# A change to a kernel

A Trainium2 kernel in raw Bass. Each change is traced through the code before it is run; then its result is given, and at the end why.

## The inputs

The reference program's inputs, by name, type and shape:

~~~text
x: float32 [64, 32, 512]
itok_B_0_15: int32 [64]
itok_Bx16_0_63: int32 [64, 16]
itok_B_207_1644: int32 [64]
itok_B_0_7: int32 [64]
L0_cond_weights: float32 [16, 32, 32]
L0_ffn_qweight: int32 [64, 512]
L0_ffn_qzeros: int32 [4, 64]
L0_ffn_scales: float16 [4, 512]
L0_ffn_bias: float16 [512]
L1_cond_Wq: float32 [4096, 512]
L1_cond_Wk: float32 [1024, 512]
L1_cond_Wv: float32 [1024, 512]
L1_cond_Wo: float32 [512, 4096]
L1_cond_q_norm_w: float32 [128]
L1_cond_k_norm_w: float32 [128]
L1_cond_k_cache: float32 [64, 32, 8, 128]
L1_cond_v_cache: float32 [64, 32, 8, 128]
L1_ffn_W_up: float32 [512, 512]
L1_ffn_gate_w: float32 [4, 512]
L1_ffn_expert_bias: float32 [4]
L1_ffn_lora_A: float32 [4, 8, 512]
L1_ffn_lora_B: float32 [4, 512, 8]
L2_cond_W: float32 [512, 512]
L2_cond_lora_A: float32 [16, 512, 16]
L2_cond_lora_B: float32 [16, 16, 512]
L2_ffn_w1q: float32 [1376, 128]
L2_ffn_a1: float32 [2, 512]
L2_ffn_b1: float32 [1376, 2]
L2_ffn_w3q: float32 [1376, 128]
L2_ffn_a3: float32 [2, 512]
L2_ffn_b3: float32 [1376, 2]
L2_ffn_w2q: float32 [512, 344]
L2_ffn_a2: float32 [2, 1376]
L2_ffn_b2: float32 [512, 2]
L3_cond_W: float32 [512, 512]
L3_cond_Wr: float32 [8, 512]
L3_cond_A: float32 [8, 16, 512]
L3_cond_B: float32 [8, 512, 16]
L3_ffn_qweight_t: int8 [512, 512]
L3_ffn_wscale: float32 [512]
L3_ffn_bias: float32 [512]
~~~

## The kernel

This version passes the check below. Parts that the changes do not touch are left out, as marked.

~~~python
from contextlib import ExitStack
import numpy as np
import concourse.bass as bass
from concourse import mybir
F32 = mybir.dt.float32
BF16 = mybir.dt.bfloat16
F16 = mybir.dt.float16
I32 = mybir.dt.int32
U32 = mybir.dt.uint32
ALU = mybir.AluOpType
ACT = mybir.ActivationFunctionType
AX = mybir.AxisListType
P = 128
B, S, HID = 64, 32, 512
TOK = B * S
KC = HID // P
GB = P // S
GROUPS = B // GB
D = 128
HQ, HK = 32, 8
REP = HQ // HK
HALVES = 2
HKH, HQH = HK // HALVES, HQ // HALVES
HT = HQH + HKH
PAGES, PSIZE, NPP = 64, 32, 16
L = NPP * PSIZE
LC = L // P
KEYS = L + S
ROUNDS = HALVES * GROUPS
UNITS = GB * HKH
# ... lines 31 to 39 stand in the diff
    v_row = sb("v_row", [P, GB, LC], U32)
    xT = sb("xT", [P, KC, P], F32)
    tab = sb("tab", [P, 4, D], F32)
    raw = sb("raw", [P, HT, D], F32)
    v_raw = sb("v_raw", [P, HKH * D], F32)
    sq = sb("sq", [P, 2, 512], F32)
    ss = sb("ss", [P, HT], F32)
# ... lines 47 to 53 stand in the diff
    mask = sb("mask", [P, GB, L], BF16)
    zero = sb("zero", [P, S], F32)
    s_new = sb("s_new", [P, 2, HKH, S], F32)
    nmax_new = sb("nmax_new", [P, 2], F32)
    s_sb = sb("s_sb", [P, 2, KEYS], F32)
    nmax = sb("nmax", [P, 2], F32)
    rsum = sb("rsum", [P, 2], F32)
    rinv = sb("rinv", [P, 2], F32)
# ... lines 62 to 78 stand in the diff
    dma_v = [sem(f"dma_v{i}") for i in range(2)]
    dma_y = sem("dma_y")
    projected, raw_copied, squared, summed = (sem(n) for n in ("projected", "raw_copied", "squared", "summed"))
    rstd_step, rope_step, half_made = sem("rstd_step"), sem("rope_step"), sem("half_made")
# ... lines 83 to 93 stand in the diff
            e.wait_ge(s, n)
    def rounds(e, body):
        body(0)
        with e.Fori(1, ROUNDS - 1) as r:
            body(r)
        body(ROUNDS - 1)
    last = lambda r: isinstance(r, int) and r == ROUNDS - 1
    first = lambda r: isinstance(r, int) and r == 0
    with nc.Block() as block:
        @block.sync
        def _(e):
            e.dma_start(bt[:, :], A["block_table"]).then_inc(dma_bt, 16)
            e.wait_ge(dma_bt, 16)
            def body(r, half, g):
                for b in range(GB):
                    if b == 1:
                        wait(e, weighed, UNITS * r)
# ... lines 111 to 117 stand in the diff
                        e.dma_start(k_sb[:, b % 2, j, :, :], A["kT"][bass.ds(page * HALVES + half, 1), :, :, :].rearrange("a d h s -> (a d) h s")).then_inc(dma_k[b % 2], 16)
                if not first(r):
                    e.wait_ge(y_copied, r)
                    e.dma_start(y_d[bass.ds(r - 1, 1), :, :].rearrange("a p n -> (a p) n"), y_sb[:, :]).then_inc(dma_y, 16)
            body(0, 0, 0)
            with e.Fori(1, GROUPS) as g:
                body(g, 0, g)
            with e.Fori(0, GROUPS) as g:
                body(g + GROUPS, 1, g)
            e.wait_ge(y_copied, ROUNDS)
            e.dma_start(y_d[ROUNDS - 1, :, :], y_sb[:, :]).then_inc(dma_y, 16)
            e.wait_ge(dma_y, 16 * ROUNDS)
# ... lines 130 to 136 stand in the diff
            def load_rows(r):
                if not first(r):
                    for i in range(2):
                        e.wait_ge(dma_v[i], 16 * LC * 2 * r)
                e.tensor_copy(v_row[:, :, :], v_rows[:, bass.ds(r * (GB * LC), GB * LC)].rearrange("p (b c) -> p b c", b=GB)).then_inc(rows_ready, 1)
                e.wait_ge(rows_ready, r + 1)
            def load_v(r, b):
                wait(e, weighed, UNITS * r + HKH * (b - 1))
                e.sem_inc(passed, 1)
                for c in range(LC):
# ... lines 147 to 259 stand in the diff
                wait(e, masked, n - 1)
                e.matmul(ps_s[u % 2][:, :], qT[:, h, b, :, :].rearrange("p r s -> p (r s)"), k_sb[:, b % 2, :, h, :],
# ... lines 262 to 353 stand in the diff
                             ps_oT[:, :].rearrange("p (h s) -> p h s", h=REP), ACT.Copy).then_inc(o_copied, 1)
            def copy_y(r):
                e.wait_ge(wo_done, r + 1)
                wait(e, dma_y, 16 * r)
                e.activation(y_sb[:, :], ps_t[0][:, :], ACT.Copy).then_inc(y_copied, 1)
            def body(r):
                for t in range(NQT):
                    e.wait_ge(q_turned, NQT * r + t + 1)
# ... lines 362 to 370 stand in the diff
                if not first(r):
# ... lines 372 to 386 stand in the diff
            copy_y(ROUNDS - 1)
# ... lines 388 to 405 stand in the diff
                e.sem_inc(passed, 1)
                e.tensor_tensor_reduce(out=s_sb[:, u % 2, L:KEYS], in0=s_new[:, b % 2, h, :], in1=zero[:, :], scale=-SCALE, scalar=3e38,
                                       op0=ALU.add, op1=ALU.min, accum_out=nmax_new[:, u % 2:u % 2 + 1]).then_inc(new_ready, 1)
                e.wait_ge(scored, n + 1)
                e.wait_ge(new_ready, n + 1)
                e.sem_inc(passed, 1)
# ... lines 412 to 447 stand in the diff
                sums(0, t)
            rounds(e, body)
MAGIC = 12582912.0
PI = float(np.pi)
C1, C2 = 6.28125, 0.0019350051879882812
# ... lines 453 to 459 stand in the diff
    zz = sb("zz", [P, KC, HID], I32)
    diff = sb("diff", [P, KC, HID], F32)
    sc = sb("sc", [P, KC, HID], F16)
    wd = sb("wd", [P, KC, HID], F16)
    bias = sb("bias", [P, HID], F16)
    cond = sb("cond", [1, B], I32)
    bd = sb("bd", [P, GROUPS, P], F32)
    posi = sb("posi", [P, GROUPS], I32)
    posf = sb("posf", [P, GROUPS], F32)
    offs = sb("offs", [P, 1], F32)
    invf = sb("invf", [P, D // 2], F32)
    w4 = sb("w4", [P, 4, D], F32)
    ang = sb("ang", [P, GROUPS, D // 2], F32)
    kk = sb("kk", [P, GROUPS, D // 2], F32)
    aa = sb("aa", [P, GROUPS, D // 2], F32)
    sn = sb("sn", [P, GROUPS, D // 2], F32)
    cs = sb("cs", [P, GROUPS, D // 2], F32)
    ns = sb("ns", [P, GROUPS, D // 2], F32)
    tabs = sb("tabs", [P, GROUPS, 4, D], F32)
    btx = sb("btx", [P, HALVES, B * LC], I32)
# ... lines 480 to 487 left out
    ps_y = [pb(f"ps_y{i}", [P, KC, P], F32) for i in range(2)]
    ps_f = [pb(f"ps_f{i}", [P, HID], F32) for i in range(2)]
    ps_x = [pb(f"ps_x{i}", [P, KC, P], F32) for i in range(2)]
    dma_q, dma_c, dma_t = sem("a_dma_q"), sem("a_dma_c"), sem("a_dma_t")
    dma_x = [sem(f"a_dma_x{i}") for i in range(2)]
    out_x = [sem(f"a_out_x{i}") for i in range(2)]
    out_xT = [sem(f"a_out_xT{i}") for i in range(2)]
    out_tab, dma_bd, bd_zero = sem("a_out_tab"), sem("a_dma_bd"), sem("a_bd_zero")
    chain, deq, ang_ready, trig, tab_ready = (sem(n) for n in ("a_chain", "a_dequantised", "a_angles", "a_trig", "a_tables"))
    mixed, mix_copied, ffn_done, half_ready, sum_ready, x1_ready, x1_turned, x1T_copied, rounded = (sem(n) for n in (
# ... lines 498 to 505 left out
    def wait(e, s, n):
        if not isinstance(n, int) or n > 0:
            e.wait_ge(s, n)
    with nc.Block() as block:
        @block.sync
        def _(e):
            e.dma_start(cond[:, :], A["cond0"]).then_inc(dma_c, 16)
            for to, of in ((sh, "shifts"), (qw, "qweight_w"), (qz, "qzeros_w"), (sc, "scales_w"), (bias, "bias0_w")):
                e.dma_start(to[:], A[of]).then_inc(dma_q, 16)
            e.dma_start(xa[:, 0, :], A["x_w"][0]).then_inc(dma_x[0], 16)
            e.wait_ge(dma_c, 16)
            e.wait_ge(bd_zero, 1)
            with e.Fori(0, GROUPS) as g:
                for b in range(GB):
                    c = e.value_load(cond[0:1, bass.ds(g * GB + b, 1)], min_val=0, max_val=STATES - 1)
                    e.dma_start(bd[S * b:S * b + S, bass.ds(g, 1), S * b:S * b + S].rearrange("p a n -> p (a n)"),
                                A["cond_w"][bass.ds(c, 1), :, :].rearrange("a c d -> (a c) d")).then_inc(dma_bd, 16)
            def store_xT(g, i):
                e.wait_ge(x1T_copied, g + 1)
                e.dma_start(x1T_d[bass.ds(g, 1), :, :, :].rearrange("a p k n -> (a p) k n"), x1T[:, i, :, :]).then_inc(out_xT[i], 16)
            def body(g, i, k):
                if not (isinstance(g, int) and g == GROUPS - 1):
                    wait(e, x1_ready, g)
                    n = k if i == 0 else k + 1
                    e.dma_start(xa[:, 1 - i, :], A["x_w"][bass.ds(g + 1, 1), :, :].rearrange("a p n -> (a p) n")).then_inc(dma_x[1 - i], 16)
                e.wait_ge(x1_ready, g + 1)
                e.dma_start(x1_d[bass.ds(g, 1), :, :].rearrange("a p n -> (a p) n"), x1[:, i, :]).then_inc(out_x[i], 16)
                if not (isinstance(g, int) and g == 0):
                    store_xT(g - 1, 1 - i)
            groups(e, body)
            store_xT(GROUPS - 1, 1)
            for i in range(2):
                e.wait_ge(out_x[i], 16 * (GROUPS // 2))
                e.wait_ge(out_xT[i], 16 * (GROUPS // 2))
        @block.gpsimd
        def _(e):
# ... lines 542 to 547 stand in the diff
        @block.tensor
        def _(e):
            e.wait_ge(dma_bd, 16 * B)
            def mix(g, i, k):
                e.wait_ge(dma_x[i], 16 * (k + 1))
                wait(e, mix_copied, g - 1)
                for c in range(KC):
                    m = e.matmul(ps_y[i][:, c, :], xa[:, i, c * P:(c + 1) * P], bd[:, bass.ds(g, 1), :].rearrange("p a n -> p (a n)"), start=True, stop=True)
                m.then_inc(mixed, 1)
            def ffn(g, i):
                e.wait_ge(mix_copied, g + 1)
                wait(e, half_ready, g - 1)
# ... lines 560 to 562 left out
            def turn(g, i):
                e.wait_ge(x1_ready, g + 1)
                wait(e, x1T_copied, g - 1)
                for c in range(KC):
                    m = e.transpose(ps_x[i][:, c, :], x1[:, i, c * P:(c + 1) * P], ident[:, :])
# ... lines 568 to 570 left out
            def body(g, i, k):
                if not (isinstance(g, int) and g == GROUPS - 1):
                    mix(g + 1, 1 - i, k if i == 0 else k + 1)
                ffn(g, i)
                if not (isinstance(g, int) and g == 0):
                    turn(g - 1, 1 - i)
# ... lines 577 to 579 left out
        def _(e):
# ... lines 581 to 583 left out
            def mix_copy(g, i):
                e.wait_ge(mixed, g + 1)
                wait(e, ffn_done, g - 1)
                e.activation(yT[:, i, :, :], ps_y[i][:, :, :], ACT.Copy).then_inc(mix_copied, 1)
            def turn_copy(g, i, k):
                e.wait_ge(x1_turned, g + 1)
                wait(e, out_xT[i], 16 * k)
                e.activation(x1T[:, i, :, :], ps_x[i][:, :, :], ACT.Copy).then_inc(x1T_copied, 1)
            mix_copy(0, 0)
            def body(g, i, k):
                if not (isinstance(g, int) and g == GROUPS - 1):
                    mix_copy(g + 1, 1 - i)
                if not (isinstance(g, int) and g == 0):
                    turn_copy(g - 1, 1 - i, k - 1 if i == 0 else k)
# ... lines 598 to 600 left out
        def _(e):
            done = [0]
            def step(ins):
                done[0] += 1
                ins.then_inc(chain, 1)
                e.wait_ge(chain, done[0])
# ... lines 607 to 613 left out
            e.tensor_tensor(wd[:], diff[:], sc[:], ALU.mult).then_inc(deq, 1)
# ... lines 615 to 617 left out
            HD = D // 2
# ... lines 619 to 632 left out
            for s in (0, 2):
                for h in range(2):
                    at = slice(h * HD, h * HD + HD)
                    e.tensor_tensor(tabs[:, :, s, at], cs[:], w4[:, s, at].unsqueeze(1).broadcast_to([P, GROUPS, HD]), ALU.mult).then_inc(tab_ready, 1)
                    e.tensor_tensor(tabs[:, :, s + 1, at], (ns if h == 0 else sn)[:], w4[:, s + 1, at].unsqueeze(1).broadcast_to([P, GROUPS, HD]), ALU.mult).then_inc(tab_ready, 1)
            def body(g, i, k):
                e.wait_ge(ffn_done, g + 1)
                e.tensor_copy(f16[:, i, :], ps_f[i][:, :]).then_inc(half_ready, 1)
                e.wait_ge(half_ready, g + 1)
                e.tensor_tensor(s16[:, i, :], f16[:, i, :], bias[:], ALU.add).then_inc(sum_ready, 1)
                e.wait_ge(sum_ready, g + 1)
                wait(e, out_x[i], 16 * k)
                wait(e, x1_turned, g - 1)
                e.tensor_tensor(x1[:, i, :], xa[:, i, :], s16[:, i, :], ALU.add).then_inc(x1_ready, 1)
# ... lines 647 to 650 left out
HC = HF // 4
# ... lines 652 to 655 left out
BF = mybir.dt.bfloat16
# ... lines 657 to 660 left out
def tail(nc, sb, pb, sem, A, x1_d, y_d, out_d, ident):
# ... lines 662 to 697 left out
    xT = two("xT", [P, KC, P])
# ... lines 699 to 717 left out
    qf, qb, qT = two("qf", [P, HID]), two("qb", [P, HID], BF), two("qT", [P, KC, P], BF)
    bank = [[pb(f"c_ps{p}{i}", [P, 512], F32) for i in range(4)] for p in range(2)]
# ... lines 720 to 735 left out
    with nc.Block() as block:
        @block.sync
        def _(e):
# ... lines 739 to 756 left out
            def body(k):
                for p in range(2):
                    if not (isinstance(k, int) and k == I_STEPS - 1):
                        e.wait_ge(event["c_done"], 2 * k + p + 1)
                        load(k + 1, p)
                for p in range(2):
                    e.wait_ge(event["out_ready"], 2 * k + p + 1)
                    e.dma_start(out_d[bass.ds(2 * k + p, 1), :, :].rearrange("a p n -> (a p) n"), outb[p][:, :]).then_inc(stored[p], 16)
# ... lines 765 to 770 left out
        def _(e):
# ... lines 772 to 782 left out
            with e.Fori(0, I_STEPS) as k:
# ... lines 784 to 816 left out
                for j in range(4):
                    at = slice(j * HC, (j + 1) * HC)
# ... lines 819 to 860 left out
        def _(e):
# ... lines 862 to 864 left out
            with e.Fori(0, I_STEPS) as k:
# ... lines 866 to 884 left out
                for p in both:
                    e.wait_ge(event["us_turned"], 2 * k + p + 1)
                    e.activation(usT[p][:, 0:2, :], four(bank[p][0])[:, 0:2, :], ACT.Copy)
                    e.activation(usT[p][0:UCH[2][1], 2, :], four(bank[p][0])[0:UCH[2][1], 2, :], ACT.Copy).then_inc(event["usT_copied"], 1)
# ... lines 889 to 899 left out
        def _(e):
# ... lines 901 to 909 left out
            with e.Fori(0, I_STEPS) as k:
                done = [0]
                def step(ins):
                    done[0] += 1
                    ins.then_inc(chain, 1)
                    e.wait_ge(chain, CH * k + done[0])
                    e.sem_inc(passed, 1)
                both = (0, 1)
                for p in both:
                    e.wait_ge(dma_y[p], 16 * (k + 1))
                    e.wait_ge(dma_yb[p], 16 * (k + 1))
                    e.tensor_tensor(a[p][:, :], a[p][:, :], yin[p][:, :], ALU.add).then_inc(event["a_sum"], 1)
                for p in both:
# ... lines 923 to 928 left out
                    e.tensor_tensor(zm[p][:, :].rearrange("p (e r) -> p e r", e=E1), bank[p][2][:, E1:E1 + E1 * R1].rearrange("p (e r) -> p e r", e=E1),
                                    oh[p][:, 0:E1].unsqueeze(2).broadcast_to([P, E1, R1]), ALU.mult).then_inc(event["z_masked"], 1)
                for p in both:
                    e.wait_ge(event["delta"], 2 * k + p + 1)
                    e.wait_ge(dma_x1[p], 16 * (k + 1))
                    e.tensor_tensor(x2[p][:, :], x1[p][:, :], bank[p][1][:, :], ALU.add).then_inc(event["x2_ready"], 1)
                for p in both:
                    e.wait_ge(event["xr_done"], 2 * k + p + 1)
                    e.tensor_tensor(xrm[p][:, :], bank[p][2][0:GB * R2, 0:P], bmask[:, :], ALU.mult).then_inc(event["xr_masked"], 1)
                for p in both:
                    e.wait_ge(event["cT_copied"], 2 * k + p + 1)
                    e.tensor_reduce(sT[p][:, :], xT[p][:, :, :].rearrange("p k n -> p n k"), AX.X, ALU.add).then_inc(event["s_summed"], 1)
                for p in both:
                    e.wait_ge(event["t_done"], 2 * k + p + 1)
                    e.tensor_scalar(t13[p][:, :], bank[p][2][:, 0:2 * LR], 0.5, None, ALU.mult).then_inc(event["t_copied"], 1)
                for j in range(4):
                    for p in both:
                        e.wait_ge(silued, 8 * k + 2 * j + p + 1)
                        e.tensor_tensor(u[p][:, j * HC:(j + 1) * HC], sg[p][:, j % 2, :], bank[p][2 * (j % 2) + 1][:, 0:HC], ALU.mult).then_inc(multiplied, 1)
                for p in both:
# ... lines 949 to 954 left out
                    e.tensor_scalar(us[p][:, HC:UX], tt2[p][:, :], 0.5, None, ALU.mult).then_inc(event["u_summed"], 1)
                for p in both:
                    e.wait_ge(event["x3_done"], 2 * k + p + 1)
                    e.tensor_tensor(x3[p][:, :], x2[p][:, :], bank[p][1][:, :], ALU.add).then_inc(event["x3_ready"], 1)
# ... lines 959 to 966 left out
                for p in both:
# ... lines 968 to 974 left out
                    e.tensor_scalar(gx[p][:, :, :], oh[p][:, :].unsqueeze(2).broadcast_to([P, E3, R3]), 2.0, None, ALU.mult).then_inc(event["g_ready"], 1)
                for p in both:
                    e.wait_ge(event["g_copied"], 2 * k + p + 1)
                    e.tensor_tensor(hg[p][:, :], bank[p][3][:, 0:P], gT[p][:, :], ALU.mult).then_inc(event["hg_ready"], 1)
                for p in both:
# ... lines 980 to 984 left out
                    step(e.tensor_scalar(qf[p][:, :], cc[p][:, :], inv[p][:, 0:1], MAGIC_R, ALU.mult, ALU.add))
                    step(e.tensor_scalar(qf[p][:, :], qf[p][:, :], -MAGIC_R, QMAX, ALU.add, ALU.min))
                    e.tensor_scalar(qb[p][:, :], qf[p][:, :], -QMAX, None, ALU.max).then_inc(event["q_ready"], 1)
                for p in both:
                    e.wait_ge(event["d_done"], 2 * k + p + 1)
                    step(e.tensor_scalar(qf[p][:, :], bank[p][1][:, :], isc[p][:, 0:1], None, ALU.mult))
                    step(e.tensor_tensor(qf[p][:, :], qf[p][:, :], wsc[:, :], ALU.mult))
                    step(e.tensor_tensor(qf[p][:, :], qf[p][:, :], bias3[:, :], ALU.add))
                    e.wait_ge(stored[p], 16 * (k + 1))
                    e.tensor_tensor(outb[p][:, :], qf[p][:, :], x3[p][:, :], ALU.add).then_inc(event["out_ready"], 1)
                assert done[0] == CH, done
def program(nc, A, out):
    x1_d = nc.dram_tensor("x1_scratch", (GROUPS, P, HID), F32, kind="Internal").ap()
    x1T_d = nc.dram_tensor("x1T_scratch", (GROUPS, P, KC, P), F32, kind="Internal").ap()
    tab_d = nc.dram_tensor("rope_scratch", (GROUPS, P, 4, D), F32, kind="Internal").ap()
    y_d = nc.dram_tensor("y_scratch", (ROUNDS, P, HID), F32, kind="Internal").ap()
    def tools(ctx):
        return (lambda n, s, d: ctx.enter_context(nc.sbuf_tensor(n, s, d)),
                lambda n, s, d: ctx.enter_context(nc.psum_tensor(n, s, d)))
    with ExitStack() as whole:
        sem = lambda n: whole.enter_context(nc.semaphore(n))
        sb, _ = tools(whole)
        ident = sb("ident_sb", [P, P], F32)
        iota = sb("iota_sb", [P, L], F32)
        seqf = sb("seqf", [P, HALVES * B], F32)
        v_rows = sb("v_rows", [P, HALVES * B * LC], U32)
        dma_const = sem("dma_const")
        with nc.Block() as block:
            @block.sync
            def _(e):
# ... lines 1015 to 1026 stand in the diff
def chunks(m):
    k, n = m.shape
    return m.reshape(k // P, P, n).transpose(1, 0, 2)
def rows(v, n=P):
    return np.broadcast_to(v, (n,) + v.shape)
def laid_out(i):
    i32 = np.int32
    tok = np.arange(P)
    a = {}
    a["ident"] = np.eye(P, dtype=np.float32)
    a["iota"] = rows(np.arange(L, dtype=np.float32))
    a["shifts"] = (tok % NIB * 4).astype(i32)[:, None]
    a["tok_off"] = (tok % S).astype(np.float32)[:, None]
    a["inv_freq"] = rows((np.float32(1.0) / np.float32(10000.0) ** (np.arange(0, D, 2, dtype=np.float32) / np.float32(D))).astype(np.float32))
# ... lines 1041 to 1043 left out
    a["c_bmask"] = (np.arange(GB * R2)[:, None] // R2 == tok[None, :] // S).astype(np.float32)
# ... lines 1045 to 1052 left out
    a["seq_tok"] = np.repeat(seq.reshape(GROUPS, GB).T, S, axis=0)
    a["seq_all"] = rows(np.tile(seq, HALVES))
    qw, kw = i["L1_cond_q_norm_w"], i["L1_cond_k_norm_w"]
    swap = lambda v: np.concatenate([v[D // 2:], v[:D // 2]])
# ... lines 1057 to 1091 left out
def kernel(**inputs):
# ... lines 1093 to 1096 left out
    A = {n: nc.dram_tensor("in_" + n, v.shape, mybir.dt.from_np(v.dtype), kind="ExternalInput").ap() for n, v in arrays.items()}
# ... lines 1098 to 1101 left out
~~~

## The check

Each version is built for the chip and then run in the instruction-level simulator with its race detector on. The run must end, and the outputs must be finite and agree with the reference within bounds. A version can fail by a data race, a semaphore race, a deadlock, NaN or inf, wrong values, a read of memory that it has not written, or a refusal by the build. The simulator fills memory that was never written with NaN and refuses most reads of bytes that still belong to an earlier tile. The race detector takes semaphore waits and drains, with what follows from them, as order. Queue order serves between TensorE's matmuls and transposes, except in the row-tile case below; on another engine it does not order a compute instruction's write after an earlier compute instruction's read, whatever the distance. It also counts as data races, when nothing orders them, two engines on one PSUM bank and 32-partition quadrant, reads included; two matmuls from different row tiles of one tiling mode into one bank and quadrant; and two Pool instructions in which different Q7 cores both read or both write the same 16 partitions, the cores being counted from each operand's start partition. A wait on an engine's compute instruction covers its earlier compute instructions. Most reads of SBUF or PSUM bytes last written under another tensor's name are refused, padding included.

## Change 1, to the kernel above

~~~diff
--- before.py
+++ after.py
@@ -31,9 +31,7 @@
 SCALE = 1.0 / float(np.sqrt(D))
 EPS = 1e-6
 NEG = -1e30
-def attention(nc, sb, pb, sem, x1T_d, tab_d, y_d, A, ident, iota, seqf, v_rows):
-    wqkv = sb("wqkv", [P, KC, (HQH + 2 * HKH) * D], F32)
-    wo = sb("wo", [P, HQH, HID], F32)
+def attention(nc, sb, pb, sem, wqkv, wo, dma_wqkv, dma_wo, x1T_d, tab_d, y_d, A, ident, iota, seqf, v_rows):
     k_sb = sb("k_sb", [P, 2, NPP, HKH, PSIZE], F32)
     v_sb = sb("v_sb", [P, 2, LC, HKH * D], F32)
     bt = sb("bt", [1, B * NPP], I32)
@@ -47,7 +45,7 @@
     rstd = sb("rstd", [P, HT], F32)
     mhalf = sb("mhalf", [P, HT], F32)
     rot = sb("rot", [P, HT, D], F32)
-    tmp = sb("tmp", [P, HT, D // 2], F32)
+    tmp = sb("tmp", [P, 3 * HT // 5, D // 2], F32)
     qT = sb("qT", [P, HKH, GB, REP, S], F32)
     kT_new = sb("kT_new", [P, HKH, P], F32)
     v_new = sb("v_new", [S, GB, HKH * D], F32)
@@ -62,17 +60,16 @@
     p_sb = sb("p_sb", [P, 2, KEYS], F32)
     pT = sb("pT", [P, 2, LC, P], F32)
     pT_new = sb("pT_new", [S, 2, P], F32)
-    o_sb = sb("o_sb", [P, 2, D], F32)
     oT = sb("oT", [P, HQH, P], F32)
     y_sb = sb("y_sb", [P, HID], F32)
     ps_s = [pb(f"ps_s{i}", [P, L], F32) for i in range(2)]
-    ps_new = pb("ps_new", [P, HKH, S], F32)
-    ps_pT = pb("ps_pT", [P, LC, P], F32)
-    ps_pTn = pb("ps_pTn", [P, P], F32)
+    ps_new = pb("ps_new", [P, 512], F32)
+    ps_pT = pb("ps_pT", [P, LC * P], F32)
+    ps_pTn = pb("ps_pTn", [P, 512], F32)
     ps_oT = pb("ps_oT", [P, P], F32)
-    ps_o = pb("ps_o", [P, 512], F32)
-    ps_t = [pb("ps_t", [P, 512], F32), ps_o]
-    dma_wqkv, dma_wo, dma_x, dma_tab, dma_bt = (sem(n) for n in ("dma_wqkv", "dma_wo", "dma_x", "dma_tab", "dma_bt"))
+    ps_t = [pb(f"ps_t{i}", [P, 512], F32) for i in range(2)]
+    ps_q = [ps_s[0], ps_s[1], ps_pT, ps_new, ps_pTn]
+    dma_x, dma_tab, dma_bt = (sem(n) for n in ("dma_x", "dma_tab", "dma_bt"))
     dma_vn = sem("dma_vn")
     new_scored, new_copied, new_ready, zeroed, rows_ready = (sem(n) for n in ("new_scored", "new_copied", "new_ready", "zeroed", "rows_ready"))
     dma_k = [sem(f"dma_k{i}") for i in range(2)]
@@ -83,11 +80,12 @@
     q_turned, q_copied = sem("q_turned"), sem("q_copied")
     scored, masked, mask_made, exped = sem("scored"), sem("masked"), sem("mask_made"), sem("exped")
     p_turned, p_copied_a, p_copied_v = sem("p_turned"), sem("p_copied_a"), sem("p_copied_v")
-    weighed, inverted, normed, o_turned, o_copied = (sem(n) for n in ("weighed", "inverted", "normed", "o_turned", "o_copied"))
+    weighed, inverted, normed, o_copied = (sem(n) for n in ("weighed", "inverted", "normed", "o_copied"))
     wo_done, y_copied = sem("wo_done"), sem("y_copied")
     NT = (HQH + 2 * HKH) * D // 512
     NQT = HT * D // 512
-    TILE_AT = [1, 2, 4, 5, 7, 8]
+    TILE_AT = [0, 1, 2, 3, 5, 10]
+    bank_of = lambda t: (t + 1) % 2
     passed = sem("passed")
     def wait(e, s, n):
         if not isinstance(n, int) or n > 0:
@@ -111,7 +109,7 @@
                         e.wait_ge(raw_copied, NT * (r + 1))
                         for a in range(GB):
                             e.dma_start(v_new[:, a, :], v_raw[S * a:S * a + S, :]).then_inc(dma_vn, 16)
-                    wait(e, weighed, UNITS * r + HKH * (b - 1))
+                    wait(e, scored, UNITS * r + HKH * (b - 1))
                     pages = [e.value_load(bt[0:1, bass.ds(g * (GB * NPP) + b * NPP + j, 1)], min_val=0, max_val=PAGES - 1)
                              for j in range(NPP)]
                     for j, page in enumerate(pages):
@@ -130,7 +128,9 @@
         @block.gpsimd
         def _(e):
             def load_w(half):
-                e.dma_start(wqkv[:, :, :], A["wqkv_w"][half]).then_inc(dma_wqkv, 16)
+                for t in range(NT):
+                    at = slice(512 * t, 512 * t + 512)
+                    e.dma_start(wqkv[:, :, at], A["wqkv_w"][half][:, :, at]).then_inc(dma_wqkv, 16)
             def load_x(g):
                 e.dma_start(xT[:, :, :], x1T_d[bass.ds(g, 1), :, :, :].rearrange("a p k n -> (a p) k n")).then_inc(dma_x, 16)
                 e.dma_start(tab[:, :, :], tab_d[bass.ds(g, 1), :, :, :].rearrange("a p k n -> (a p) k n")).then_inc(dma_tab, 16)
@@ -147,113 +147,119 @@
                     e.indirect_dma_start(out=v_sb[:, b % 2, c, :], out_offset=None, in_=A["v_rows_w"],
                                          in_offset=bass.IndirectOffsetOnAxis(ap=v_row[:, b, c:c + 1], axis=0)).then_inc(dma_v[b % 2], 16)
             H2 = D // 2
-            parts = [(0, HQH, 0), (HQH, HKH, 2)]
-            def norm(r):
-                e.wait_ge(summed, NQT * (r + 1))
+            STEPS = 15
+            parts = [[(0, 12, 0)], [(12, HQH - 12, 0), (HQH, HKH, 2)]]
+            def rotate(r, i, gathers=None):
+                h0, h1 = ((0, 12), (12, HT))[i]
+                n, tiles = h1 - h0, (3, NQT)[i]
+                done = STEPS * r + 6 * i
+                e.wait_ge(summed, NQT * r + tiles)
                 e.sem_inc(passed, 1)
-                e.tensor_scalar(ss[:, :], ss[:, :], 1.0 / D, EPS, ALU.mult, ALU.add).then_inc(rstd_step, 1)
-                e.wait_ge(rstd_step, 2 * r + 1)
-                e.tensor_tensor(rstd[:, :], ss[:, :], mhalf[:, :], ALU.pow).then_inc(rstd_step, 1)
-                e.wait_ge(rstd_step, 2 * r + 2)
-                e.wait_ge(raw_copied, NT * (r + 1))
-                e.tensor_tensor(raw[:, :, :], raw[:, :, :], rstd[:, :].unsqueeze(2).broadcast_to([P, HT, D]), ALU.mult).then_inc(rope_step, 1)
-                e.wait_ge(rope_step, 9 * r + 1)
-                e.wait_ge(dma_tab, 16 * (r + 1))
-            def rope_cos(r):
-                wait(e, q_turned, NQT * r)
-                for h0, n, t in parts:
-                    e.tensor_tensor(rot[:, h0:h0 + n, :], raw[:, h0:h0 + n, :], tab[:, t, :].unsqueeze(1).broadcast_to([P, n, D]), ALU.mult).then_inc(rope_step, 1)
-            def rope_sin(r, i):
-                to, of = ((0, H2), (H2, 0))[i]
-                if i:
-                    e.wait_ge(rope_step, 9 * r + 6)
-                for h0, n, t in parts:
-                    e.tensor_tensor(tmp[:, h0:h0 + n, :], raw[:, h0:h0 + n, of:of + H2],
-                                    tab[:, t + 1, to:to + H2].unsqueeze(1).broadcast_to([P, n, H2]), ALU.mult).then_inc(rope_step, 1)
-                e.wait_ge(rope_step, 9 * r + 5 + 3 * i)
-                e.tensor_tensor(rot[:, :, to:to + H2], rot[:, :, to:to + H2], tmp[:, :, :], ALU.add).then_inc(rope_step, 1)
-                e.wait_ge(rope_step, 9 * r + 6 + 3 * i)
-            def body(r, xg=None):
-                load_v(r, 2)
+                e.tensor_scalar(ss[:, h0:h1], ss[:, h0:h1], 1.0 / D, EPS, ALU.mult, ALU.add).then_inc(rstd_step, 1)
+                e.wait_ge(rstd_step, 4 * r + 2 * i + 1)
+                e.tensor_tensor(rstd[:, h0:h1], ss[:, h0:h1], mhalf[:, h0:h1], ALU.pow).then_inc(rstd_step, 1)
+                e.wait_ge(rstd_step, 4 * r + 2 * i + 2)
+                e.wait_ge(raw_copied, NT * r + tiles)
+                e.tensor_tensor(raw[:, h0:h1, :], raw[:, h0:h1, :], rstd[:, h0:h1].unsqueeze(2).broadcast_to([P, n, D]), ALU.mult).then_inc(rope_step, 1)
+                done = done + 1
+                e.wait_ge(rope_step, done)
+                if i == 0:
+                    e.wait_ge(dma_tab, 16 * (r + 1))
+                    wait(e, q_turned, NQT * r)
+                for a, m, t in parts[i]:
+                    e.tensor_tensor(rot[:, a:a + m, :], raw[:, a:a + m, :], tab[:, t, :].unsqueeze(1).broadcast_to([P, m, D]), ALU.mult).then_inc(rope_step, 1)
+                done = done + len(parts[i])
+                for half, (to, of) in enumerate(((0, H2), (H2, 0))):
+                    if half:
+                        if gathers is not None:
+                            gathers()
+                        e.wait_ge(rope_step, done)
+                    for a, m, t in parts[i]:
+                        e.tensor_tensor(tmp[:, a - h0:a - h0 + m, :], raw[:, a:a + m, of:of + H2],
+                                        tab[:, t + 1, to:to + H2].unsqueeze(1).broadcast_to([P, m, H2]), ALU.mult).then_inc(rope_step, 1)
+                    done = done + len(parts[i])
+                    e.wait_ge(rope_step, done)
+                    e.tensor_tensor(rot[:, h0:h1, to:to + H2], rot[:, h0:h1, to:to + H2], tmp[:, 0:n, :], ALU.add).then_inc(rope_step, 1)
+                    done = done + 1
+                e.wait_ge(rope_step, done)
+            def body(r, xg=None, weights=False):
+                if last(r):
+                    load_v(r, 2)
+                    load_v(r, 3)
+                    return
+                rotate(r + 1, 0, lambda: load_v(r, 2))
+                rotate(r + 1, 1)
                 load_v(r, 3)
-                if last(r):
-                    return
-                norm(r + 1)
-                rope_cos(r + 1)
                 load_rows(r + 1)
                 load_v(r + 1, 0)
-                rope_sin(r + 1, 0)
-                rope_sin(r + 1, 1)
+                e.wait_ge(raw_copied, NT * (r + 2))
                 if xg is not None:
                     load_x(xg)
+                if weights:
+                    load_w(1)
                 load_v(r + 1, 1)
             e.dma_start(xT[:, :, :], x1T_d[0]).then_inc(dma_x, 16)
-            load_w(0)
             e.dma_start(tab[:, :, :], tab_d[0]).then_inc(dma_tab, 16)
-            e.dma_start(wo[:, :, :], A["wo_w"][0]).then_inc(dma_wo, 16)
             e.memset(mhalf[:, :], -0.5).then_inc(half_made, 1)
             e.wait_ge(half_made, 1)
             load_rows(0)
             load_v(0, 0)
             load_v(0, 1)
-            norm(0)
-            rope_cos(0)
-            rope_sin(0, 0)
-            rope_sin(0, 1)
+            rotate(0, 0)
+            rotate(0, 1)
+            e.wait_ge(raw_copied, NT)
             load_x(1)
             body(0, 2)
             with e.Fori(1, GROUPS - 2) as r:
                 body(r, r + 2)
-            body(GROUPS - 2, 0)
-            load_w(1)
+            body(GROUPS - 2, 0, weights=True)
             body(GROUPS - 1, 1)
-            body(GROUPS, 2)
             e.wait_ge(wo_done, GROUPS)
             e.dma_start(wo[:, :, :], A["wo_w"][1]).then_inc(dma_wo, 16)
+            body(GROUPS, 2)
             with e.Fori(GROUPS + 1, ROUNDS - 2) as r:
                 body(r, r + (2 - GROUPS))
             body(ROUNDS - 2)
             body(ROUNDS - 1)
         @block.tensor
         def _(e):
-            def project(r, t, bank):
+            def project(r, t):
                 if t == 0:
                     e.wait_ge(dma_x, 16 * (r + 1))
-                    e.wait_ge(dma_wqkv, 32 if r is GROUPS else 16)
+                if r is 0 or r is GROUPS:
+                    e.wait_ge(dma_wqkv, 16 * ((NT if r else 0) + t + 1))
+                if t == 1:
                     wait(e, y_copied, r - 1)
-                else:
-                    e.wait_ge(raw_copied, NT * r + t)
-                    e.wait_ge(squared, NQT * r + t)
+                wait(e, raw_copied, NT * r + max(t - 1, 0))
                 for k in range(KC):
-                    m = e.matmul(ps_t[bank][:, :], xT[:, k, :], wqkv[:, k, 512 * t:512 * t + 512], start=k == 0, stop=k == KC - 1)
+                    m = e.matmul(ps_t[bank_of(t)][:, :], xT[:, k, :], wqkv[:, k, 512 * t:512 * t + 512], start=k == 0, stop=k == KC - 1)
                 m.then_inc(projected, 1)
             def turn_q(r):
-                e.wait_ge(rope_step, 9 * (r + 1))
+                e.wait_ge(rope_step, 15 * (r + 1))
+                wait(e, masked, UNITS * r)
+                wait(e, p_copied_a, UNITS * r)
+                wait(e, p_copied_v, UNITS * r)
+                wait(e, new_copied, GB * r)
                 for t in range(NQT):
-                    if t < 2:
-                        wait(e, raw_copied, NT * (r + 1))
-                        wait(e, squared, NQT * (r + 1))
-                        wait(e, y_copied, r - 1)
-                        wait(e, normed, UNITS * r)
-                    else:
-                        e.wait_ge(q_copied, NQT * r + t - 1)
                     for h in range(4):
-                        m = e.transpose(ps_t[t % 2][:, h * P:(h + 1) * P], rot[:, 4 * t + h, :], ident[:, :])
+                        m = e.transpose(ps_q[t][:, h * P:(h + 1) * P], rot[:, 4 * t + h, :], ident[:, :])
                     m.then_inc(q_turned, 1)
-            def out_product(r):
-                e.wait_ge(o_copied, UNITS * (r + 1))
-                e.wait_ge(q_copied, NQT * (r + 2) if not last(r) else NQT * (r + 1))
-                wait(e, y_copied, r)
-                for h in range(HQH):
+            OUT_FIRST = 6
+            def out_product(r, h0, h1):
+                if h0 == 0:
+                    e.wait_ge(o_copied, UNITS * (r + 1))
+                    e.wait_ge(raw_copied, NT * (r + 2) if not last(r) else NT * (r + 1))
+                for h in range(h0, h1):
                     m = e.matmul(ps_t[0][:, :], oT[:, h, :], wo[:, h, :], start=h == 0, stop=h == HQH - 1)
-                m.then_inc(wo_done, 1)
+                if h1 == HQH:
+                    m.then_inc(wo_done, 1)
             def score(r, u):
                 b, h = divmod(u, HKH)
                 n = UNITS * r + u
                 if h == 0:
                     wait(e, new_copied, GB * r + b)
                     for i in range(HKH):
-                        m = e.matmul(ps_new[:, i, :], qT[:, i, b, :, :].rearrange("p r s -> p (r s)"),
+                        m = e.matmul(ps_new[:, i * S:(i + 1) * S], qT[:, i, b, :, :].rearrange("p r s -> p (r s)"),
                                      kT_new[:, i, S * b:S * b + S], start=True, stop=True)
                     m.then_inc(new_scored, 1)
                     e.wait_ge(dma_k[b % 2], 16 * NPP * (2 * r + b // 2 + 1))
@@ -262,92 +268,86 @@
                          start=True, stop=True).then_inc(scored, 1)
             def turn_p(r, u):
                 n = UNITS * r + u
-                e.wait_ge(exped, n + 1)
+                e.wait_ge(normed, n + 1)
                 wait(e, p_copied_a, n)
                 for c in range(LC):
-                    e.transpose(ps_pT[:, c, :], p_sb[:, u % 2, c * P:(c + 1) * P], ident[:, :])
+                    e.transpose(ps_pT[:, c * P:(c + 1) * P], p_sb[:, u % 2, c * P:(c + 1) * P], ident[:, :])
                 wait(e, p_copied_v, n)
-                e.transpose(ps_pTn[0:S, :], p_sb[:, u % 2, L:KEYS], ident[:, :]).then_inc(p_turned, 1)
+                e.transpose(ps_pTn[0:S, 0:P], p_sb[:, u % 2, L:KEYS], ident[:, :]).then_inc(p_turned, 1)
             def weigh(r, u):
                 b, h = divmod(u, HKH)
                 n = UNITS * r + u
                 if u == 0:
                     e.wait_ge(dma_vn, 16 * GB * (r + 1))
-                    e.wait_ge(q_copied, NQT * (r + 1))
                 if h == 0:
                     e.wait_ge(dma_v[b % 2], 16 * LC * (2 * r + b // 2 + 1))
                 e.wait_ge(p_copied_a, n + 1)
                 e.wait_ge(p_copied_v, n + 1)
-                wait(e, normed, n)
+                wait(e, o_copied, n)
                 for c in range(LC):
-                    e.matmul(ps_o[:, 0:D], pT[:, u % 2, c, :], v_sb[:, b % 2, c, h * D:(h + 1) * D], start=c == 0, stop=False)
-                e.matmul(ps_o[:, 0:D], pT_new[:, u % 2, :], v_new[:, b, h * D:(h + 1) * D], start=False, stop=True).then_inc(weighed, 1)
-            def turn_o(r, u):
-                n = UNITS * r + u
-                e.wait_ge(normed, n + 1)
-                wait(e, o_copied, n)
-                e.transpose(ps_oT[:, :], o_sb[:, u % 2, :], ident[:, :]).then_inc(o_turned, 1)
+                    e.matmul(ps_oT[:, :], v_sb[:, b % 2, c, h * D:(h + 1) * D], pT[:, u % 2, c, :], start=c == 0, stop=False)
+                e.matmul(ps_oT[:, :], v_new[:, b, h * D:(h + 1) * D], pT_new[:, u % 2, :], start=False, stop=True).then_inc(weighed, 1)
             def body(r):
                 turn_q(r)
+                if not first(r):
+                    if r is GROUPS + 1:
+                        e.wait_ge(dma_wo, 32)
+                    out_product(r - 1, 0, OUT_FIRST)
                 e.wait_ge(q_copied, NQT * (r + 1))
                 score(r, 0)
                 score(r, 1)
                 if not first(r):
-                    e.wait_ge(dma_wo, 16)
-                    out_product(r - 1)
+                    out_product(r - 1, OUT_FIRST, HQH)
                 turn_p(r, 0)
                 for u in range(UNITS):
                     if u in TILE_AT and not last(r):
-                        project(r + 1, TILE_AT.index(u), 0)
+                        project(r + 1, TILE_AT.index(u))
                     if u + 2 < UNITS:
                         score(r, u + 2)
                     weigh(r, u)
-                    if u > 0:
-                        turn_o(r, u - 1)
                     if u + 1 < UNITS:
                         turn_p(r, u + 1)
-                turn_o(r, UNITS - 1)
             for t in range(NT):
-                project(0, t, 0)
+                project(0, t)
             body(0)
+            e.wait_ge(dma_wo, 16)
             with e.Fori(1, GROUPS - 1) as r:
                 body(r)
             body(GROUPS - 1)
             body(GROUPS)
-            e.wait_ge(dma_wo, 32)
-            with e.Fori(GROUPS + 1, ROUNDS - 1) as r:
+            body(GROUPS + 1)
+            with e.Fori(GROUPS + 2, ROUNDS - 1) as r:
                 body(r)
             body(ROUNDS - 1)
-            out_product(ROUNDS - 1)
+            out_product(ROUNDS - 1, 0, HQH)
         @block.scalar
         def _(e):
             def raw_copy(r, t):
                 e.wait_ge(projected, NT * r + t + 1)
                 if t == 0:
-                    wait(e, rope_step, 9 * r)
+                    wait(e, rope_step, 15 * r)
                 if t < NQT:
                     wait(e, summed, NQT * r + max(t - 1, 0))
-                    e.activation(sq[:, t % 2, :], ps_t[0][:, :], ACT.Square).then_inc(squared, 1)
-                    e.activation(raw[:, 4 * t:4 * t + 4, :], ps_t[0][:, :].rearrange("p (h d) -> p h d", h=4), ACT.Copy).then_inc(raw_copied, 1)
+                    e.activation(sq[:, t % 2, :], ps_t[bank_of(t)][:, :], ACT.Square).then_inc(squared, 1)
+                    e.activation(raw[:, 4 * t:4 * t + 4, :], ps_t[bank_of(t)][:, :].rearrange("p (h d) -> p h d", h=4), ACT.Copy).then_inc(raw_copied, 1)
                 else:
                     wait(e, dma_vn, 16 * GB * r)
-                    e.activation(v_raw[:, :], ps_t[0][:, :], ACT.Copy).then_inc(raw_copied, 1)
+                    e.activation(v_raw[:, :], ps_t[bank_of(t)][:, :], ACT.Copy).then_inc(raw_copied, 1)
             def exp(r, u):
                 n = UNITS * r + u
                 e.wait_ge(masked, n + 1)
                 wait(e, p_turned, n - 1)
-                wait(e, inverted, n - 1)
                 e.activation(p_sb[:, u % 2, :], s_sb[:, u % 2, :], ACT.Exp, bias=nmax[:, u % 2:u % 2 + 1], scale=-1.0,
                              accum_out=rsum[:, u % 2:u % 2 + 1]).then_inc(exped, 1)
             def copy_pT(r, u):
                 n = UNITS * r + u
                 e.wait_ge(p_turned, n + 1)
                 wait(e, weighed, n - 1)
-                e.activation(pT[:, u % 2, :, :], ps_pT[:, :, :], ACT.Copy).then_inc(p_copied_a, 1)
+                e.activation(pT[:, u % 2, :, :], ps_pT[:, :].rearrange("p (c n) -> p c n", c=LC), ACT.Copy).then_inc(p_copied_a, 1)
             def copy_oT(r, u):
                 b, h = divmod(u, HKH)
                 n = UNITS * r + u
-                e.wait_ge(o_turned, n + 1)
+                e.wait_ge(weighed, n + 1)
                 if u == 0:
                     wait(e, wo_done, r)
                 e.activation(oT[:, REP * h:REP * h + REP, S * b:S * b + S],
@@ -362,9 +362,9 @@
                     if t == 0:
                         wait(e, scored, UNITS * r)
                     if t < HKH:
-                        to, of = qT[:, t, :, :, :].rearrange("p b r s -> p r b s"), ps_t[t % 2][:, :].rearrange("p (r b s) -> p r b s", r=REP, b=GB)
+                        to, of = qT[:, t, :, :, :].rearrange("p b r s -> p r b s"), ps_q[t][:, :].rearrange("p (r b s) -> p r b s", r=REP, b=GB)
                     else:
-                        to, of = kT_new[:, :, :], ps_t[t % 2][:, :].rearrange("p (h n) -> p h n", h=HKH)
+                        to, of = kT_new[:, :, :], ps_q[t][:, :].rearrange("p (h n) -> p h n", h=HKH)
                     e.activation(to, of, ACT.Copy).then_inc(q_copied, 1)
                 exp(r, 0)
                 exp(r, 1)
@@ -372,15 +372,13 @@
                     copy_y(r - 1)
                 copy_pT(r, 0)
                 for u in range(UNITS):
+                    if u in TILE_AT and not last(r):
+                        raw_copy(r + 1, TILE_AT.index(u))
                     if u + 2 < UNITS:
                         exp(r, u + 2)
-                    if u in TILE_AT and not last(r):
-                        raw_copy(r + 1, TILE_AT.index(u))
-                    if u > 0:
-                        copy_oT(r, u - 1)
+                    copy_oT(r, u)
                     if u + 1 < UNITS:
                         copy_pT(r, u + 1)
-                copy_oT(r, UNITS - 1)
             for t in range(NT):
                 raw_copy(0, t)
             rounds(e, body)
@@ -388,18 +386,17 @@
         @block.vector
         def _(e):
             def sums(r, t):
-                if True:
-                    e.wait_ge(squared, NQT * r + t + 1)
-                    if t == 0:
-                        wait(e, rstd_step, 2 * r)
-                    e.tensor_reduce(ss[:, 4 * t:4 * t + 4], sq[:, t % 2, :].rearrange("p (h d) -> p h d", h=4), AX.X, ALU.add).then_inc(summed, 1)
+                e.wait_ge(squared, NQT * r + t + 1)
+                if t == 0:
+                    wait(e, rstd_step, 4 * r)
+                e.tensor_reduce(ss[:, 4 * t:4 * t + 4], sq[:, t % 2, :].rearrange("p (h d) -> p h d", h=4), AX.X, ALU.add).then_inc(summed, 1)
             def mask_scores(r, u):
                 b, h = divmod(u, HKH)
                 n = UNITS * r + u
                 if h == 0:
                     e.tensor_scalar(mask[:, b, :], iota[:, :], seqf[:, bass.ds(GB * r + b, 1)], NEG, ALU.is_ge, ALU.mult).then_inc(mask_made, 1)
                     e.wait_ge(new_scored, GB * r + b + 1)
-                    e.tensor_copy(s_new[:, b % 2, :, :], ps_new[:, :, :]).then_inc(new_copied, 1)
+                    e.tensor_copy(s_new[:, b % 2, :, :], ps_new[:, 0:HKH * S].rearrange("p (h s) -> p h s", h=HKH)).then_inc(new_copied, 1)
                     e.wait_ge(mask_made, GB * r + b + 1)
                     e.wait_ge(new_copied, GB * r + b + 1)
                 wait(e, exped, n - 1)
@@ -412,36 +409,31 @@
                 e.tensor_tensor_reduce(out=s_sb[:, u % 2, 0:L], in0=ps_s[u % 2][:, :], in1=mask[:, b, :], scale=-SCALE,
                                        scalar=nmax_new[:, u % 2:u % 2 + 1], op0=ALU.add, op1=ALU.min,
                                        accum_out=nmax[:, u % 2:u % 2 + 1]).then_inc(masked, 1)
-            def invert(r, u):
+            def norm(r, u):
                 n = UNITS * r + u
                 e.wait_ge(exped, n + 1)
-                wait(e, normed, n - 1)
                 e.reciprocal(rinv[:, u % 2:u % 2 + 1], rsum[:, u % 2:u % 2 + 1]).then_inc(inverted, 1)
+                e.wait_ge(inverted, n + 1)
+                e.tensor_scalar(p_sb[:, u % 2, :], p_sb[:, u % 2, :], rinv[:, u % 2:u % 2 + 1], None, ALU.mult).then_inc(normed, 1)
             def copy_pT(r, u):
                 n = UNITS * r + u
                 e.wait_ge(p_turned, n + 1)
                 wait(e, weighed, n - 1)
-                e.tensor_copy(pT_new[:, u % 2, :], ps_pTn[0:S, :]).then_inc(p_copied_v, 1)
-            def norm(r, u):
-                n = UNITS * r + u
-                e.wait_ge(weighed, n + 1)
-                e.wait_ge(inverted, n + 1)
-                wait(e, o_turned, n - 1)
-                e.tensor_scalar(o_sb[:, u % 2, :], ps_o[:, 0:D], rinv[:, u % 2:u % 2 + 1], None, ALU.mult).then_inc(normed, 1)
+                e.tensor_copy(pT_new[:, u % 2, :], ps_pTn[0:S, 0:P]).then_inc(p_copied_v, 1)
             def body(r):
                 mask_scores(r, 0)
+                norm(r, 0)
                 mask_scores(r, 1)
                 copy_pT(r, 0)
-                invert(r, 0)
                 for u in range(UNITS):
+                    if u + 1 < UNITS:
+                        norm(r, u + 1)
                     if u + 2 < UNITS:
                         mask_scores(r, u + 2)
-                    norm(r, u)
                     if u in TILE_AT[:NQT] and not last(r):
                         sums(r + 1, TILE_AT.index(u))
                     if u + 1 < UNITS:
                         copy_pT(r, u + 1)
-                        invert(r, u + 1)
             e.memset(zero[:, :], 0.0).then_inc(zeroed, 1)
             e.wait_ge(zeroed, 1)
             for t in range(NQT):
@@ -453,7 +445,7 @@
 C3 = 2 * PI - C1 - C2
 COND_C, STATES = 32, 16
 NIB = 8
-def embed(nc, sb, pb, sem, A, x1_d, x1T_d, tab_d, ident, seqf, v_rows):
+def embed(nc, sb, pb, sem, wqkv, wo, dma_wqkv, dma_wo, A, x1_d, x1T_d, tab_d, ident, seqf, v_rows):
     qw = sb("qw", [P, KC, HID], I32)
     sh = sb("sh", [P, 1], I32)
     qz = sb("qz", [P, KC, HID // NIB], I32)
@@ -542,6 +534,10 @@
             e.memset(bd[:], 0.0).then_inc(bd_zero, 1)
             for to, of in ((posi, "seq_tok"), (offs, "tok_off"), (invf, "inv_freq"), (w4, "rope_w"), (btx, "bt_rows"), (voff, "row_off"), (seqi, "seq_all")):
                 e.dma_start(to[:], A[of]).then_inc(dma_t, 16)
+            for t in range((HQH + 2 * HKH) * D // 512):
+                at = slice(512 * t, 512 * t + 512)
+                e.dma_start(wqkv[:, :, at], A["wqkv_w"][0][:, :, at]).then_inc(dma_wqkv, 16)
+            e.dma_start(wo[:, :, :], A["wo_w"][0]).then_inc(dma_wo, 16)
             e.wait_ge(tab_ready, 8)
             e.dma_start(tab_d.rearrange("g p k n -> p g (k n)"), tabs[:].rearrange("p g k n -> p g (k n)")).then_inc(out_tab, 16)
             e.wait_ge(out_tab, 16)
@@ -1015,12 +1011,17 @@
                 e.dma_start(ident[:, :], A["ident"]).then_inc(dma_const, 16)
                 e.dma_start(iota[:, :], A["iota"]).then_inc(dma_const, 16)
                 e.wait_ge(dma_const, 32)
-        with ExitStack() as ctx:
-            sb, pb = tools(ctx)
-            embed(nc, sb, pb, sem, A, x1_d, x1T_d, tab_d, ident, seqf, v_rows)
-        with ExitStack() as ctx:
-            sb, pb = tools(ctx)
-            attention(nc, sb, pb, sem, x1T_d, tab_d, y_d, A, ident, iota, seqf, v_rows)
+        with ExitStack() as both:
+            sb, _ = tools(both)
+            wqkv = sb("wqkv", [P, KC, (HQH + 2 * HKH) * D], F32)
+            wo = sb("wo", [P, HQH, HID], F32)
+            dma_wqkv, dma_wo = sem("dma_wqkv"), sem("dma_wo")
+            with ExitStack() as ctx:
+                sb, pb = tools(ctx)
+                embed(nc, sb, pb, sem, wqkv, wo, dma_wqkv, dma_wo, A, x1_d, x1T_d, tab_d, ident, seqf, v_rows)
+            with ExitStack() as ctx:
+                sb, pb = tools(ctx)
+                attention(nc, sb, pb, sem, wqkv, wo, dma_wqkv, dma_wo, x1T_d, tab_d, y_d, A, ident, iota, seqf, v_rows)
         with ExitStack() as ctx:
             sb, pb = tools(ctx)
             tail(nc, sb, pb, sem, A, x1_d, y_d, out, ident)
~~~

### Trace

1. Hunks in order.
- `attention` signature: `wqkv`, `wo`, `dma_wqkv`, `dma_wo` become arguments.
- `tmp` shrinks to 3*HT//5 heads; `o_sb` goes.
- PSUM: `ps_new`, `ps_pT`, `ps_pTn` become flat 512-wide; `ps_o` goes; `ps_t` is two banks; `ps_q` aliases five banks.
- `o_turned` goes; `TILE_AT` and `bank_of` change.
- sync: K loads wait on `scored`.
- gpsimd: `load_w` becomes six DMAs on `dma_wqkv`; `rotate` replaces norm/rope; body order changes.
- tensor: new waits in `project`, `turn_q`; `out_product` is split; `weigh` writes `ps_oT` directly.
- scalar, vector: bank indices, 15 rope steps, `norm` scales `p_sb`.
- `embed`: issues seven weight DMAs. `program`: weights get an outer scope.

2. PSUM space. Are eight banks enough? `ps_s` 2, `ps_new` 1, `ps_pT` 1, `ps_pTn` 1, `ps_oT` 1 (a whole bank if padded), `ps_t` 2: eight. Each matmul output is at most 512 fp32. It fits.

3. SBUF in `embed`, now with the weights alive. `wqkv` is 4*3072*4 = 49152 and `wo` 32768: 81920 bytes. Printed embed tensors: `qw`, `zz`, `diff`, `bd` 32768; `sc`, `wd` 8192; `qz`, `bias` 2048; `cond` 256; `w4` 2048; six angle tensors 24576; `tabs` 32768; `btx` 2048; small ones about 450. That is about 105150. The constants in `program` add 5120. The sum is about 192190 of about 208 KiB usable. Eight declaration lines are left out, so the exact total cannot be formed; printed uses (`xa`, `yT`, `f16`, `s16`, `x1`, `x1T`, `seqi`) suggest about 19 KB more. No refusal is shown. Attention loses 3072 bytes.

4. Rotation counts. HT = 20. Part 0: scaling 1, cos 1, sin 1, add 1, sin 1, add 1 = 6. Part 1: 1+2+2+1+2+1 = 9. The total is 15, as `STEPS` and `15 * (r + 1)` say. `tmp` needs 12 then 8 heads and has 12. Is `tmp` overwritten before an add has read it? `e.wait_ge(rope_step, done)` stands before the second half and at the end of each part.

5. `ss` and `raw`, split: the Pool works on heads 0:12 after `summed` NQT*r+3 while tiles 3 and 4 write 12:20, which are disjoint. `sums` at t=0 waits `rstd_step` 4*r and `raw_copy` at t=0 waits `rope_step` 15*r. These hold.

6. Projection banks: t=0..5 use 1,0,1,0,1,0. Tile t waits `raw_copied` NT*r+t-1, so tile t-2 has been read out; its Square came earlier on ACT. At t=1, bank 0 was also used by out_product(r-2); `wait(e, y_copied, r - 1)` covers copy_y(r-2). The next out_product waits for all six raw copies. No conflict.

7. `turn_q` borrows five banks. Their last readers are covered by `masked` UNITS*r, `p_copied_a`, `p_copied_v` and `new_copied` GB*r. `score` comes after `q_copied` NQT*(r+1), so borrowed banks are not rewritten early.

8. Removed waits: `norm` writes `rinv` without waiting on `normed`. Slot u%2 was read by unit n-2. exp(n) waits `p_turned` n-1; turn_p(n-2) waited `normed` n-1; norm(n) waits `exped` n+1. The chain orders it, and the same chain covers `rsum` and `p_sb`.

9. `weigh`: out = v.T @ pT gives [D, queries], with the K=32 ending matmul from `v_new` and `pT_new`, shapes [32,128] each. `wait(e, o_copied, n)` protects `ps_oT`; `copy_oT` waits `weighed` n+1. Normalising before the product gives the same mathematics.

10. Deadlock, middle unit u. PE: project, score(u+2), weigh(u), turn_p(u+1). ACT: raw_copy, exp(u+2), copy_oT(u), copy_pT(u+1). DVE: norm(u+1), mask(u+2), sums, copy_pT(u+1). turn_p(u+1) needs norm(u+1), which needs exp(u+1) from the previous unit. mask(u+2) needs `exped` u+1, also earlier. exp(u+2) needs turn_p(u), earlier. load_v(r,2) sits behind three tiles' sums (units 0 to 2) and is needed at unit 8; load_v(r,3) sits behind tile 4 (unit 5) and is needed at unit 12. At round 16 the Pool waits `wo_done` 16, which PE reaches before its turn_p(16,0); gathers for b=0,1 were already issued. No cycle.

11. K slots: loading b waits `scored` 16r+4(b-1), which ends the units of b-2. For b=0 that is 16r-4, the end of b=2 of the previous round. Closed. `wo` half 1 is loaded after `wo_done` 16, and body 17 waits `dma_wo` 32. Closed.

12. `dma_wqkv`. Does wait 16*(t+1) name particular DMAs? In `embed` the Pool issues six DMAs back to back:
`e.dma_start(wqkv[:, :, at], ...).then_inc(dma_wqkv, 16)`
Nothing is waited between them. The reader does
`e.wait_ge(dma_wqkv, 16 * ((NT if r else 0) + t + 1))`
At r=0, t=0 the threshold is 16 while up to 96 can arrive. Sixteen engines each post +1 per DMA. The Trainium skill's DMA page says that two DMAs in flight sharing one semaphore let a wait pass on the later DMA's early increments, and that one queue does not order completion. So, if nothing before the wait orders the six, threshold 16 can be met by a mixture of the tiles' increments, with columns 0:512 not landed.

13. Does something before the wait order all six? `embed` afterwards waits `tab_ready` and `out_tab`; neither concerns `dma_wqkv`, and it is assumed here that a block end is not a wait on these DMAs. On the printed lines no wait on `dma_wqkv` stands between the DMAs and `project(0, 0)`. If nothing else orders them, only t=5, with 96, is unambiguous.

14. The second load repeats it: `load_w(1)` issues six more after `raw_copied` NT*16, and project(16,0) waits 112 of 192. `r is GROUPS` holds for 16, so these partial waits are really emitted. The old code had one DMA per value, 16 then 32, with the second gated. Other streams kept one semaphore per slot: `dma_v[b % 2]`, `dma_k[b % 2]`.

15. Weighing. Banks, slots, counts and the engine cycle close. What remains is step 12: intermediate thresholds on a semaphore with six unordered increments, met first at project(0,0), before any attention data flows. Unless something else orders the increments, it is an ambiguous wait on every schedule by order, even if in time all weights have landed during `embed`. The corresponding data race on `wqkv` is the same fault seen from memory. The forecast is a semaphore race; the remaining chance of a pass is that completions on the single Pool queue are taken as ordered.

Verdict before the run: it fails with a semaphore race (chance of passing: 33 in 100).

### Result

The version failed with a semaphore race.

~~~text
SemaphoreRace: PE (I-6614) waits for semaphore $101 dma_wqkv >= 112, which can be met by Pool (I-5123) (incremented it to 112) and also by Pool (I-5128) (incremented it to 192): on hardware the wait may pass after either.
~~~

## Trying a fix

Steps 12 and 14: PE's `dma_wqkv >= 112` in `project(16, 0)` is met by Pool I-5123 (112) or I-5128 (192), both from `load_w(1)`. A repair must count the whole batch. One wait, 96 or 192 before tile 0, needs no extra semaphores and mends both loads.

~~~diff
--- before.py
+++ after.py
@@ -227,6 +227,6 @@
                 if t == 0:
                     e.wait_ge(dma_x, 16 * (r + 1))
-                if r is 0 or r is GROUPS:
-                    e.wait_ge(dma_wqkv, 16 * ((NT if r else 0) + t + 1))
+                if t == 0 and (r is 0 or r is GROUPS):
+                    e.wait_ge(dma_wqkv, 16 * NT * (2 if r else 1))
                 if t == 1:
                     wait(e, y_copied, r - 1)
~~~

The wait for 96 leaves only `load_w(1)` uncounted, and that load waits for `raw_copied` 96, which follows the first projections. The wait for 192 counts every increment. All six DMAs stay, and Pool issues them without needing `project(16, 0)`, so no new cycle appears. No space or semaphore is added. The remaining risk is a later fault that the race hid; the bank and slot waits recounted in the trace hold. Chance of passing: 85 in 100.

The patched version passed the check.

The run confirms that waiting for the whole batch clears the race; the patched version was not run on a chip. The patch cures the fault but adds more order than needed: `project` no longer starts on tile 0 while later columns still load. The try's "must count the whole batch" is too strict: one semaphore per column tile, incremented in `load_w` and `embed`, would keep that overlap. The wait for 96 was not tested alone.

## Why change 1 failed

The rule is in the Trainium skill's DMA page: a wait on a semaphore shared by DMAs in flight can pass before the intended data has landed. On a chip tile 0 could multiply stale columns of the first half's weights; not run. The older kernel loaded all columns in one DMA per half, waiting 16 then 32, so no increments mixed.

The trace in hindsight. Step 14 decided it, by the rule that step 12 states.

Step 15's "met first at project(0,0)" is not what the run reported: the reported wait is the one in `project(16, 0)`, and the threshold at `project(0, 0)` is 16.

Step 13's "block end is not a wait on these DMAs" is a guess, as no printed line shows what a block's end waits for. Its claim that the `out_tab` wait does not concern `dma_wqkv` is too strong as well: by the Trainium skill's DMA page an increment lands only after every earlier write of its DMA engine, and a DMA issued from Pool is counted by all 16 engines, so that wait may also cover the first load, which Pool issued before it. No such wait follows `load_w(1)` before `project(16, 0)`. The message does not say whether the first load's waits race too, and the patch changed both loads' waits together. Step 3 rested partly on left-out declarations.

The patched version changes nothing but the wait in `project`, so its pass settles the doubt on space and, for the simulator only, the doubts on banks and deadlock in steps 2 to 11.

To carry over. When one DMA is split into several that are issued without waits between them, check every wait on their shared semaphore: unless something else already orders the reader after them, only the full total is unambiguous among them, so for a reader that starts after one part, give that part a semaphore of its own, or let the issuer wait for the parts already issued before it issues the next.
